# A change to a kernel

A Trainium2 kernel in raw Bass. Each change is traced through the code before it is run; then its result is given, and at the end why.

## The inputs

From the reference program:

~~~python
kernel_name = 'mk_decoder_preln_d2_seqx_r4_bdb4b0'
~~~

The reference program's inputs, by name, type and shape:

~~~text
x: float32 [32, 128, 256]
ctx_1024: float32 [32, 128, 256]
L0_attn_Wq: float32 [256, 256]
L0_attn_bq: float32 [256]
L0_attn_Wk: float32 [256, 256]
L0_attn_bk: float32 [256]
L0_attn_Wv: float32 [256, 256]
L0_attn_bv: float32 [256]
L0_xattn_W_Q: float32 [16, 256, 16]
L0_xattn_W_K: float32 [16, 256, 16]
L0_xattn_W_V: float32 [16, 256, 16]
L0_xattn_g_w: float32 [256, 256]
L0_xattn_g_b: float32 [256]
L0_xattn_out_w: float32 [256, 256]
L0_xattn_out_b: float32 [256]
L0_ffn_Wg: float32 [256, 8]
L0_ffn_W1: float32 [8, 256, 512]
L0_ffn_W2: float32 [8, 256, 512]
L0_ffn_W3: float32 [8, 512, 256]
L1_attn_omega_proj_w: float32 [2016, 256]
L1_attn_omega_proj_b: float32 [2016]
L1_attn_omega_out_w: float32 [256, 64]
L1_attn_omega_out_b: float32 [256]
L1_attn_vq_proj_in_w: float32 [64, 256]
L1_attn_vq_proj_in_b: float32 [64]
L1_attn_vq_proj_out_w: float32 [256, 64]
L1_attn_vq_proj_out_b: float32 [256]
L1_attn_codebook: float32 [64, 64]
L1_attn_omega_mix: float32 []
L1_attn_vq_mix: float32 []
L1_attn_norm_w: float32 [256]
L1_xattn_Wq: float32 [256, 256]
L1_xattn_bq: float32 [256]
L1_xattn_Wk: float32 [256, 16]
L1_xattn_bk: float32 [16]
L1_xattn_Wv: float32 [256, 16]
L1_xattn_bv: float32 [16]
L1_ffn_routing_W: float32 [8, 256]
L1_ffn_expert_bias: float32 [8]
L1_ffn_sW1: float32 [256, 128]
L1_ffn_sb1: float32 [128]
L1_ffn_sW2: float32 [128, 256]
L1_ffn_sb2: float32 [256]
L1_ffn_rW1: float32 [8, 256, 128]
L1_ffn_rb1: float32 [8, 128]
L1_ffn_rW2: float32 [8, 128, 256]
L1_ffn_rb2: float32 [8, 256]
~~~

## The kernel

This version passes the check below. Parts that the changes do not touch are left out, as marked.

~~~python
import concourse.bass as bass
from concourse import mybir
from contextlib import ExitStack
f32 = mybir.dt.float32
f16 = mybir.dt.float16
bf16 = mybir.dt.bfloat16
i32 = mybir.dt.int32
u32 = mybir.dt.uint32
ALU = mybir.AluOpType
ACT = mybir.ActivationFunctionType
AX = mybir.AxisListType.X
B, S, D = 32, 128, 256
# ... lines 13 to 15 left out
GT = GB * S
NG = B // GB
LN_EPS = 1e-5
E = 8
ONES = 32
TERMS = ((0, 0), (0, 1), (1, 0))
NH, HD = 16, 16
# ... lines 23 to 42 left out
class RowStats:
# ... lines 44 to 49 left out
    def run(self, dve, X, g):
# ... lines 51 to 54 left out
        dve.tensor_tensor(self.apart[:, :], mean_e, mean_o, ALU.subtract).then_inc(self.summed, 1)
# ... lines 56 to 64 left out
class Front:
    def __init__(self, c, X, ident, power, turn, used, kept=None):
# ... lines 67 to 70 left out
        if kept is None:
# ... lines 72 to 84 left out
    def row(self, g, b):
        return self.xn[:, b, :] if self.kept is None else self.kept[:, g * GB + b, :]
    def norm(self, dve, g, first=False):
# ... lines 88 to 90 left out
        for b in range(GB):
            dve.tensor_scalar(self.row(g, b), self.X[:, g * GB + b, :], self.rs.mean[:, b:b + 1],
                              self.rstd[:, b:b + 1], ALU.subtract, ALU.mult).then_inc(self.xn_done, 1)
# ... lines 94 to 106 left out
    def low(self, dve, g):
        dve.wait_ge(self.xh_done, g + 1)
        dve.tensor_tensor(self.xl[:, :, :], self.turn[:, :, :], self.xh[:, :, :], ALU.subtract)\
           .then_inc(self.xl_done, 1)
# ... lines 111 to 135 left out
class SplitHeld:
# ... lines 137 to 145 left out
    def low(self, dve, which=None):
        for n in which or range(self.count):
            dve.wait_ge(self.high_done, n + 1)
            dve.scalar_tensor_tensor(self.parts[n][1], self.views[n], self.factor, self.parts[n][0],
                                     ALU.mult, ALU.subtract).then_inc(self.low_done, 1)
class SplitLoaded:
    WIDE, RING = 2048, 2
    def __init__(self, c, area, jobs):
# ... lines 154 to 160 left out
        self.loaded = [c.sem(f"loaded{i}") for i in range(self.RING)]
        self.high_done, self.low_done = c.sem("high_done"), c.sem("low_done")
    def stage(self, n):
        at = n % self.RING * self.WIDE
        return self.area[:, at:at + self.pieces[n][0].shape[1]]
    def load(self, sp):
        for n, (src, hi, lo, factor) in enumerate(self.pieces):
            if n >= self.RING:
                sp.wait_ge(self.low_done, n - self.RING + 1)
            sp.dma_start(self.stage(n), src).then_inc(self.loaded[n % self.RING], 16)
    def high(self, act):
        for n, (src, hi, lo, factor) in enumerate(self.pieces):
            act.wait_ge(self.loaded[n % self.RING], 16 * (n // self.RING + 1))
            act.activation(hi, self.stage(n), ACT.Copy, scale=factor).then_inc(self.high_done, 1)
    def low(self, dve):
        for n, (src, hi, lo, factor) in enumerate(self.pieces):
            dve.wait_ge(self.high_done, n + 1)
            dve.scalar_tensor_tensor(lo, self.stage(n), factor, hi, ALU.mult, ALU.subtract).then_inc(self.low_done, 1)
# ... lines 179 to 195 left out
def softmax_attention(nc, sems, X, ident, power, A, ahead):
    SCALE = 16.0
    with ExitStack() as scope:
# ... lines 199 to 218 left out
        ex = {n: c.sb(f"{n}exp", [P, DC, GT]) for n in "kv"}
# ... lines 220 to 228 left out
        kv = {(n, w): c.sem(f"{n}_{w}") for n in "kv" for w in ("max", "maxb", "dif", "exp", "sum", "rec")}
# ... lines 230 to 236 left out
        with nc.Block() as block:
# ... lines 238 to 246 left out
            def _(pe):
# ... lines 248 to 260 left out
                def main(g, first, nxt):
# ... lines 262 to 279 left out
                    if nxt is not None:
                        fr.transpose(pe, nxt)
                    pe.wait_ge(kv["k", "exp"], g + 1)
                    for b in range(GB):
                        t = slice(b * S, (b + 1) * S)
                        for dc in range(DC):
                            last = pe.matmul(pB[:, 0, t], ex["k"][:, dc, t], qT[:, dc, t], start=(dc == 0), stop=(dc == DC - 1))
                    last.then_inc(s["attended"], 1)
                    if nxt is not None:
# ... lines 289 to 294 left out
                    if nxt is not None:
# ... lines 296 to 305 left out
            def _(dve):
                def difference(n, g, psum8):
# ... lines 308 to 315 left out
                    for m in range(DC):
                        dve.scalar_tensor_tensor(eight(dif[n])[:, m * GB:(m + 1) * GB, :], psum8[:, m * GB:(m + 1) * GB, :],
                                                 bkvs[:, at, m:m + 1], spread(mb[n][:, m * GB:(m + 1) * GB], S),
                                                 ALU.add, ALU.subtract).then_inc(kv[n, "dif"], 1)
                def invert_sum(n, g):
                    dve.wait_ge(kv[n, "exp"], g + 1)
                    dve.tensor_reduce(sm[n][:, :], eight(ex[n]), AX, ALU.add).then_inc(kv[n, "sum"], 1)
                    dve.wait_ge(kv[n, "sum"], g + 1)
                    dve.reciprocal(rs[n][:, :], sm[n][:, :]).then_inc(kv[n, "rec"], 1)
                def main(g, first, nxt):
# ... lines 326 to 331 left out
                    if nxt is not None:
                        fr.stats(dve, nxt)
                    invert_sum("k", g)
                    if nxt is not None:
# ... lines 336 to 343 left out
                    if nxt is not None:
                        fr.low(dve, nxt)
# ... lines 346 to 351 left out
                    if nxt is not None:
# ... lines 353 to 358 left out
                split.low(dve)
                fr.low(dve, 0)
# ... lines 361 to 367 left out
            def _(act):
                def exps(g):
                    for n in "vk":
                        act.wait_ge(kv[n, "dif"], g * 2 + 2)
                        act.activation(ex[n][:, :, :], dif[n][:, :, :], ACT.Exp, scale=1.0 / SCALE)\
                           .then_inc(kv[n, "exp"], 1)
                def main(g, first, nxt):
# ... lines 375 to 380 left out
                    if nxt is not None:
# ... lines 382 to 384 left out
                    if nxt is not None:
# ... lines 386 to 395 left out
            def _(pool):
                def main(g, first, nxt):
                    pool.wait_ge(kv["v", "rec"], g + 1)
                    pool.tensor_tensor(eight(vn), eight(ex["v"]), spread(rs["v"][:, :], S), ALU.mult)\
                        .then_inc(s["vn_done"], 1)
                    if nxt is not None:
# ... lines 402 to 407 left out
class Router:
# ... lines 409 to 419 left out
    def low(self, dve, g):
        fr = self.fr
        dve.wait_ge(fr.xh_done, g + 1)
        dve.tensor_tensor(self.XL[:, :, bass.ds(g * GT, GT)], fr.turn[:, :, :], self.XH[:, :, bass.ds(g * GT, GT)],
                          ALU.subtract).then_inc(fr.xl_done, 1)
    def engines(self, block):
# ... lines 426 to 454 left out
        def _(dve):
            fr.stats(dve, 0)
            fr.norm(dve, 0, first=True)
            self.split.low(dve, [0])
            with dve.Fori(0, NG - 1) as g:
                fr.stats(dve, g + 1)
                fr.norm(dve, g + 1)
                self.low(dve, g)
            self.low(dve, NG - 1)
            self.split.low(dve, range(1, self.split.count))
# ... lines 465 to 493 left out
class Shares:
# ... lines 495 to 503 left out
    def cut(self, dve, share, s, wait):
        dve.tensor_copy(self.parts[:, :, 0, :], share[:, :, :]).then_inc(s, 1)
        wait(1)
        dve.tensor_tensor(self.left1[:, :, :], share[:, :, :], self.parts[:, :, 0, :], ALU.subtract).then_inc(s, 1)
# ... lines 508 to 510 left out
        dve.tensor_tensor(self.left2[:, :, :], self.left1[:, :, :], self.parts[:, :, 1, :], ALU.subtract).then_inc(s, 1)
# ... lines 512 to 570 left out
def moe_swiglu(nc, sems, X, ident, power, A, ahead):
# ... lines 572 to 575 left out
    with ExitStack() as scope:
        c = Core(nc, scope, sems, "m_")
        owner = c.sb("owner", [P, TILES], i32)
        with ExitStack() as inner:
# ... lines 580 to 590 left out
            with ExitStack() as moving:
# ... lines 592 to 594 left out
                with nc.Block() as block:
                    block.sync(split.load)
                    block.scalar(split.high)
                    block.vector(split.low)
# ... lines 599 to 610 left out
def route(nc, r, sems, X, ident, power, A, Wg, split, SCALE, rowsN, slot, part, owner):
    lower = r.sb("lower", [P, E * E])
    before, ones = r.sb("before", [P, P], f16), r.sb("ones", [P, P], f16)
# ... lines 614 to 620 left out
    with nc.Block() as block:
# ... lines 622 to 646 left out
        def _(dve):
            fr.stats(dve, 0)
            fr.norm(dve, 0, first=True)
            split.low(dve)
            with dve.Fori(0, NG - 1) as g:
                fr.stats(dve, g + 1)
                fr.norm(dve, g + 1)
                fr.low(dve, g)
            fr.low(dve, NG - 1)
    big = "lg low ex kept share first second at picked".split()
    lg, low, ex, kept, share, first, second, at, picked = (r.sb(n, [P, B, E]) for n in big)
# ... lines 658 to 666 left out
    with nc.Block() as block:
        @block.vector
        def _(dve):
# ... lines 670 to 675 left out
            dve.tensor_tensor(low[:, :, :], lg[:, :, :], spread(top[:, :], E), ALU.subtract).then_inc(low_done, 1)
# ... lines 677 to 679 left out
            step(dve.tensor_tensor(second[:, :, :], chosen[:, :, :], first[:, :, :], ALU.subtract))
# ... lines 681 to 698 left out
            step(dve.tensor_tensor(kept[:, :, :], ex[:, :, :], chosen[:, :, :], ALU.mult))
# ... lines 700 to 706 left out
        def _(act):
            act.wait_ge(low_done, 1)
            act.activation(ex[:, :, :], low[:, :, :], ACT.Exp).then_inc(exp_done, 1)
# ... lines 710 to 718 left out
def expert_tiles(nc, c, area, ident, W1, W2, W3, SCALE, HC, owner, rows, results):
# ... lines 720 to 733 left out
    with nc.Block() as block:
# ... lines 735 to 859 left out
        def _(dve):
            def low(n, p):
                dve.wait_ge(xh_done, n + 1)
                dve.tensor_tensor(xl[p][:, :, :], turn[:, :, :], xh[p][:, :, :], ALU.subtract).then_inc(xl_done, 1)
# ... lines 864 to 872 left out
            def hidden_low(n, half):
                dve.wait_ge(hh_done, 2 * n + half + 1)
                dve.tensor_tensor(hl[half][:, :, :], h[half][:, :, :], hh[half][:, :, :], ALU.subtract)\
                   .then_inc(hl_done, 1)
            def step(n, k, p, age):
                gate(n, 0, age == 0)
                hidden_low(n, 0)
                if not starts(n, TILES - 1):
                    low(n + 1, 1 - p)
                gate(n, 1, age == 0)
                hidden_low(n, 1)
            low(0, 0)
# ... lines 885 to 891 left out
def retention(nc, sems, X, ident, power, A, ahead):
# ... lines 893 to 896 left out
    with ExitStack() as scope:
# ... lines 898 to 902 left out
        names = ("q_projected qs_projected k_projected ks_projected v_projected gate_projected q1 q2 qr qh ql qm k1 k2 "
                 "kT kh kl qm_act qm_pool vh vl gz gate scored masked simh siml0 siml1 retained kept mu_sum mu centred squared var_sum var sd "
                 "rstd normed gated gated_turned gh gl out_projected bias_added x_done ctx_in ctx_h ctx_l "
# ... lines 906 to 917 left out
        vh, vl = (c.sb(n, [P, GB, D], f16) for n in ("vh", "vl"))
# ... lines 919 to 933 left out
        def loop(eng, main):
            main(0, True, 1)
            with eng.Fori(1, NG - 1) as g:
# ... lines 937 to 940 left out
        with nc.Block() as block:
            @block.sync
            def _(sp):
# ... lines 944 to 951 left out
                with sp.Fori(1, NG) as g:
                    sp.wait_ge(s["ctx_l"], g)
                    sp.dma_start(cf[:, :, :], A["ctxT"][:, :, bass.ds(g * GT, GT)]).then_inc(s["ctx_in"], 16)
            @block.tensor
            def _(pe):
                def score(g, i, first):
# ... lines 958 to 966 left out
                    last.then_inc(s["scored"], 1)
                def retain(g, i):
                    b, dc = i // 2, i % 2
                    pe.wait_ge(s[f"siml{i % 2}"], g * GB + i // 2 + 1)
                    for h in range(HB):
                        e = slice((dc * HB + h) * HD, (dc * HB + h + 1) * HD)
                        for n, (x, y) in enumerate(TERMS):
                            last = pe.matmul(pA4[:, b, e], (simh, siml)[x][dc][:, h, :], (vh, vl)[y][:, b, e],
# ... lines 975 to 987 left out
                def main(g, first, nxt):
                    pe.wait_ge(fr.xl_done, g + 1)
                    pe.wait_ge(s["ctx_l"], g + 1)
                    x, ctx = (fr.xh, fr.xl), (ch, cl)
                    for n, ps, m, done, free in (("Q", pA, x, "q_projected", ("kept", 0)),
                                                 ("Qs", pB, x, "qs_projected", ("x_done", -1)),
                                                 ("K", pA, ctx, "k_projected", ("q1", 1)),
# ... lines 995 to 1007 left out
                    last.then_inc(s["v_projected"], 1)
# ... lines 1009 to 1012 left out
                    pe.wait_ge(s["kl"], g + 1)
# ... lines 1014 to 1018 left out
                    pe.wait_ge(s["vl"], g + 1)
                    for i in range(2, 2 * GB):
# ... lines 1021 to 1025 left out
                        if i == 5 and nxt is not None:
# ... lines 1027 to 1031 left out
                        if i == 7 and not first:
                            if nxt is not None:
# ... lines 1034 to 1044 left out
            def _(dve):
                def mask(g, i, first):
                    dc = i % 2
                    dve.wait_ge(s["scored"], half(g, i) + 1)
# ... lines 1049 to 1052 left out
                def sim_low(g, i):
                    dve.wait_ge(s["simh"], half(g, i) + 1)
                    dve.tensor_tensor(siml[1][:, :, :], sim[1][:, :, :], simh[1][:, :, :], ALU.subtract)\
                       .then_inc(s["siml1"], 1)
                def centre(g):
# ... lines 1058 to 1062 left out
                    dve.tensor_tensor(kept[:, :, :], kept[:, :, :], spread(mu[:, :], HD), ALU.subtract)\
# ... lines 1064 to 1073 left out
                def low_gated(g):
                    dve.wait_ge(s["gh"], g + 1)
                    dve.tensor_tensor(gl[:, :, :], pB[:, :, :], gh[:, :, :], ALU.subtract).then_inc(s["gl"], 1)
# ... lines 1077 to 1081 left out
                def main(g, first, nxt):
                    dve.wait_ge(s["q_projected"], g + 1)
# ... lines 1084 to 1092 left out
                    dve.wait_ge(s["k_projected"], g + 1)
# ... lines 1094 to 1099 left out
                    dve.wait_ge(s["qh"], g + 1)
                    dve.tensor_tensor(qs[1][:, :, :], qr[:, :, :], qs[0][:, :, :], ALU.subtract).then_inc(s["ql"], 1)
                    dve.wait_ge(s["ql"], g + 1)
# ... lines 1103 to 1105 left out
                    dve.wait_ge(s["vh"], g + 1)
                    dve.tensor_tensor(vl[:, :, :], pA4, vh[:, :, :], ALU.subtract).then_inc(s["vl"], 1)
# ... lines 1108 to 1117 left out
                    if nxt is not None:
# ... lines 1119 to 1124 left out
                    if nxt is not None:
# ... lines 1126 to 1128 left out
                    if nxt is not None:
                        fr.low(dve, nxt)
# ... lines 1131 to 1139 left out
                split.low(dve)
                dve.wait_ge(s["tables_in"], 16 * 8)
                fr.low(dve, 0)
# ... lines 1143 to 1146 left out
            def _(act):
                def context_high(g):
                    act.wait_ge(s["ctx_in"], g * 16 + 16)
                    if not starts(g, 0):
                        act.wait_ge(s["v_projected"], g)
                    act.activation(ch[:, :, :], cf[:, :, :], ACT.Copy).then_inc(s["ctx_h"], 1)
# ... lines 1153 to 1161 left out
                def main(g, first, nxt):
# ... lines 1163 to 1165 left out
                    act.activation(qs[0][:, :, :], qr[:, :, :], ACT.Copy).then_inc(s["qh"], 1)
                    act.wait_ge(s["qh"], g + 1)
# ... lines 1168 to 1171 left out
                    if not first:
                        act.wait_ge(s["scored"], half(g, 0))
                    act.activation(ks[0][:, :, :], kT[:, :, :], ACT.Copy).then_inc(s["kh"], 1)
                    act.wait_ge(s["v_projected"], g + 1)
                    act.activation(vh[:, :, :], pA4, ACT.Copy).then_inc(s["vh"], 1)
# ... lines 1177 to 1180 left out
                    if nxt is not None:
# ... lines 1182 to 1186 left out
                    if nxt is not None:
# ... lines 1188 to 1206 left out
            def _(pool):
                def context_low(g):
                    pool.wait_ge(s["ctx_h"], g + 1)
                    pool.tensor_tensor(cl[:, :, :], cf[:, :, :], ch[:, :, :], ALU.subtract).then_inc(s["ctx_l"], 1)
# ... lines 1211 to 1214 left out
                def main(g, first, nxt):
                    pool.wait_ge(s["qh"], g + 1)
                    for t, h in masks["pool"][:2]:
                        mask(t, h)
                    pool.wait_ge(s["kh"], g + 1)
                    pool.tensor_tensor(ks[1][:, :, :], kT[:, :, :], ks[0][:, :, :], ALU.subtract).then_inc(s["kl"], 1)
                    pool.wait_ge(s["ql"], g + 1)
                    for t, h in masks["pool"][2:]:
                        mask(t, h)
                    for i in range(0, 2 * GB, 2):
                        pool.wait_ge(s["simh"], half(g, i) + 1)
                        pool.tensor_tensor(siml[0][:, :, :], sim[0][:, :, :], simh[0][:, :, :], ALU.subtract)\
# ... lines 1227 to 1231 left out
                        if i == 2 and nxt is not None:
# ... lines 1233 to 1247 left out
def shape_tables():
# ... lines 1249 to 1263 left out
    gammas = 1.0 - np.exp(np.linspace(np.log(1.0 / 32.0), np.log(1.0 / 512.0), NH)).astype(f)
# ... lines 1265 to 1274 left out
def lie_rotation(nc, sems, X, ident, power, A, ahead):
    SCALE = 16.0
    with ExitStack() as scope:
# ... lines 1278 to 1291 left out
        with ExitStack() as inner:
# ... lines 1293 to 1299 left out
            names = "rstd xn xn_kept meant turned high low ones first_added second_added".split()
            s = {n: r.sem(n + "_done") for n in names}
            with nc.Block() as block:
# ... lines 1303 to 1317 left out
                def _(dve):
# ... lines 1319 to 1321 left out
                    def norm(g, early):
# ... lines 1323 to 1338 left out
                        for b in range(GB):
                            dve.tensor_scalar(xn[:, u, b, :], X[:, g * GB + b, :], rs.mean[:, b:b + 1], rstd[:, b:b + 1],
                                              ALU.subtract, ALU.mult).then_inc(s["xn"], 1)
                    def low(g):
                        rows = slice(g * GT, (g + 1) * GT)
                        dve.wait_ge(s["high"], g + 1)
                        dve.tensor_tensor(hT[1][0:LD, rows], pT[0:LD, g % 2, :], hT[0][0:LD, rows], ALU.subtract)\
                           .then_inc(s["low"], 1)
                    norm(0, True)
                    for g in range(1, NG):
                        norm(g, g < 2)
                        low(g - 1)
                    low(NG - 1)
# ... lines 1352 to 1369 left out
                def _(pe):
                    pe.wait_ge(s["ones"], 3)
                    def group(g, u, early):
                        pe.wait_ge(s["xn"], g * GB + GB)
                        if not early:
                            pe.wait_ge(s["low"], g - 1)
# ... lines 1376 to 1398 left out
        with ExitStack() as inner:
# ... lines 1400 to 1419 left out
            with nc.Block() as block:
# ... lines 1421 to 1476 left out
                def _(dve):
# ... lines 1478 to 1513 left out
                    step(dve.tensor_tensor(v["dif"][:, :], p2[0:B, 1024:1024 + LD], v["vq"][:, :], ALU.subtract))
# ... lines 1515 to 1524 left out
                    step(dve.scalar_tensor_tensor(shift_part[1][:, :], shift[:, :], SCALE, shift_part[0][:, :],
                                                  ALU.mult, ALU.subtract))
# ... lines 1527 to 1531 left out
                    step(dve.scalar_tensor_tensor(g1[:, :, :], m2[:, :, :], -0.5, om[:, :, :], ALU.mult, ALU.subtract))
# ... lines 1533 to 1536 left out
                    for q in range(B // 8):
                        dve.wait_ge(split_high, q + 1)
                        step(dve.scalar_tensor_tensor(pb[1][0:LD, q * 8:(q + 1) * 8, :].rearrange("p b d -> p (b d)"),
                                                      (p1, p2)[q % 2][0:LD, :], mix_scaled[:, 0:1],
                                                      pb[0][0:LD, q * 8:(q + 1) * 8, :].rearrange("p b d -> p (b d)"),
                                                      ALU.mult, ALU.subtract), settle=False)
# ... lines 1543 to 1549 left out
        with ExitStack() as inner:
# ... lines 1551 to 1558 left out
            with nc.Block() as block:
                def twos(eng, group):
                    group(0, 0, True)
                    group(1, 1, True)
                    with eng.Fori(2, NG - 1, 2) as g:
# ... lines 1564 to 1636 left out
                        invert(2 * i + 2, 0, False)
                        add(2 * i + 1, 1)
                        invert(2 * i + 3, 1, False)
                        add(2 * i + 2, 0)
                    add(NG - 1, 1)
def one_key_attention(nc, sems, X, ident, power, A, ahead):
    SCALE = 256.0
    ATT = 1.0 / float(D) ** 0.5
    SLOTS = D // HD
    UNIT = 4
    UNITS = GB * NH // UNIT
    KEPT = 3
    RING = 6
    LAG = 4
    KEY_ROWS, SHIFT = 3 * HD, 3 * HD
    VCOL = D + P
    turns = {}
    order = []
    for i in range(-1, NG):
        for u in range(UNITS):
            if i + 1 < NG:
                order.append(("unit", i + 1, u))
            if u == 1 and i >= 0:
                order.append(("turn", i, 1))
            if u == 9 and i + 1 < NG:
                order.append(("turn", i + 1, 0))
    for n, key in enumerate(order):
        turns[key] = n
    with ExitStack() as scope:
        c = Core(nc, scope, sems, "q_")
        Wq = [c.sb(f"wq{t}", [P, DC, D], f16) for t in range(2)]
        Wk = [c.sb(f"wk{t}", [P, DC, P], f16) for t in range(2)]
        Wv = [c.sb(f"wv{t}", [P, DC, HD], f16) for t in range(2)]
        split = SplitHeld(c, ahead, "mqa", [Wq, Wk, Wv], SCALE)
        pP = c.ps("pP", [P, 2, 512])
# ... lines 1672 to 1678 stand in the diff
        q_stored = [c.sem(f"q_stored{i}") for i in range(2)]
        q_loaded = [c.sem(f"q_loaded{i}") for i in range(KEPT)]
        cleared = [c.sem(f"cleared{i}") for i in range(KEPT)]
        m_placed = [c.sem(f"m_placed{i}") for i in range(2)]
        fr = Front(c, X, ident, power, pP, (s["q_projected"], 1))
        cf = [c.sb(f"ctx{i}", [P, DC, GT]) for i in range(2)]
        ch, cl = (c.sb(n, [P, DC, GT], f16) for n in ("ch", "cl"))
        width = VCOL + HD
        bias = c.sb("bias", [ONES + 1, width])
        bias16 = c.sb("bias16", [ONES + 1, width], f16)
        rows = c.sb("bias_rows", [P, width], f16)
        ones = c.sb("ones", [P, GT], f16)
        natural = c.sb("natural", [P, P])
        qhl = [c.sb(f"qhl{i}", [P, 2, DC, GT], f16) for i in range(2)]
        Q = [c.sb(f"Q{i}", [P, SLOTS, GB, S], f16) for i in range(KEPT)]
        K = [c.sb(f"K{i}", [P, GT], f16) for i in range(KEPT)]
        KM = [c.sb(f"KM{i}", [P, GT], f16) for i in range(2)]
        vs = [[c.sb(f"vs{t}{i}", [P, GB, HD + 1], f16) for i in range(KEPT)] for t in range(2)]
        mx = c.sb("mx", [P, GB * SLOTS])
        mrow = [c.sb(f"mrow{i}", [2 * SLOTS, S], f16) for i in range(2)]
        ex = [c.sb(f"ex{i}", [P, UNIT * S]) for i in range(3)]
        ph = [c.sb(f"ph{i}", [P, UNIT * S], f16) for i in range(RING)]
        pl = [c.sb(f"pl{i}", [P, UNIT * S], f16) for i in range(RING)]
        rec = c.sb("rec", [P, 2, NH])
# ... lines 1703 to 1708 stand in the diff
                    run(i, u)
        def lagged(i, u, lag):
            n = i * UNITS + u - lag
            return n if 0 <= n < NG * UNITS else None
        with nc.Block() as block:
            @block.sync
            def _(sp):
                def load_context(g):
                    if g >= 2:
                        sp.wait_ge(s["ctx_l"], g - 1)
                    sp.dma_start(cf[g % 2][:, :, :], A["ctxT"][:, :, g * GT:(g + 1) * GT]).then_inc(ctx_in[g % 2], 16)
                def store_q(g):
                    sp.wait_ge(s["qh"], DC * (g + 1))
                    sp.wait_ge(s["ql"], DC * (g + 1))
                    if g >= 2:
                        sp.wait_ge(q_loaded[(g - 2) % KEPT], 48 * ((g - 2) // KEPT + 1))
                    sp.dma_start(A["q_bounce"][g % 2].rearrange("l (a p) n -> p l a n", p=P), qhl[g % 2][:, :, :, :])\
                      .then_inc(q_stored[g % 2], 16)
                def load_q(g):
                    sp.wait_ge(q_stored[g % 2], 16 * (g // 2 + 1))
                    if g >= KEPT:
                        sp.wait_ge(s["scores"], (g - KEPT + 1) * UNITS)
                    for at, part in enumerate((0, 1, 0)):
                        sp.dma_start(Q[g % KEPT][at * HD:(at + 1) * HD, :, :, :].rearrange("e c b t -> e c (b t)"),
                                     A["q_bounce"][g % 2, part].rearrange("(c e) n -> e c n", e=HD))\
                          .then_inc(q_loaded[g % KEPT], 16)
                def place_maxima(g, half):
                    sp.wait_ge(s["taken"], turns["turn", g, half] + 1)
                    for j in range(2):
                        sp.dma_start(Q[g % KEPT][SHIFT:SHIFT + 1, :, 2 * half + j, :],
                                     mrow[half][j * SLOTS:(j + 1) * SLOTS, :]).then_inc(m_placed[half], 16)
                for at in (0, ONES):
                    sp.dma_start(bias[at:at + 1, :], A["L1_xattn_b"]).then_inc(s["bias_in"], 16)
                sp.dma_start(natural[:, :], A["natural"]).then_inc(s["bias_in"], 16)
                load_context(0)
# ... lines 1744 to 1763 left out
            def _(pe):
# ... lines 1765 to 1772 left out
                def turn_rows(g):
                    if g > 0:
                        pe.wait_ge(s["kl"], g)
                        pe.wait_ge(s["vl"], g)
# ... lines 1777 to 1784 left out
                def project_q(g):
# ... lines 1786 to 1790 left out
                    last.then_inc(s["q_projected"], 1)
                def project_kv(g):
                    pe.wait_ge(s["ctx_l"], g + 1)
                    pe.wait_ge(s["ql"], DC * (g + 1))
                    bias_then(pP[:, 0, :], rows[:, D:D + P], ones[:, :])
                    weighted(pP[:, 0, :], Wk, slice(0, P), (ch, cl)).then_inc(s["k_projected"], 1)
# ... lines 1797 to 1802 left out
                                             stop=(n == len(steps) - 1))
                    last.then_inc(s["v_projected"], 1)
                def free_turn(n):
                    if n >= 2:
                        pe.wait_ge(s["taken"], n - 1)
                    return pS[n % 2]
                def measure(g, u):
                    if u == 0:
                        if g < KEPT:
                            pe.wait_ge(cleared[g], 16)
                        pe.wait_ge(q_loaded[g % KEPT], 48 * (g // KEPT + 1))
                        pe.wait_ge(s["km"], g + 1)
                    b, at = u // 4, UNIT * (u % 4)
                    to = free_turn(turns["unit", g, u])
                    for j in range(UNIT):
                        last = pe.matmul(to[:, j, :], Q[g % KEPT][:, at + j, b, :], KM[g % 2][:, keys(b)], start=True,
                                         stop=True)
                    last.then_inc(s["scored"], 1)
                def turn_maxima(g, half):
                    to = free_turn(turns["turn", g, half])
                    pe.wait_ge(s["taken"], turns["unit", g, 8 * half + 7] + 1)
                    pe.transpose(to[0:2 * SLOTS, 0, :], mx[:, half * 2 * SLOTS:(half + 1) * 2 * SLOTS], ident[:, :])\
                        .then_inc(s["scored"], 1)
                def score(g, u):
                    n = g * UNITS + u
                    if u in (0, 8):
                        pe.wait_ge(m_placed[u // 8], 32 * (g + 1))
                    if u == 0:
                        pe.wait_ge(s["kl"], g + 1)
                    if n >= 2:
                        pe.wait_ge(s["exp"], n - 1)
                    b, h = u // 4, 4 * (u % 4)
                    still = K[g % KEPT][:, keys(b)]
                    moving = Q[g % KEPT][:, :, b, HEAD_ROWS * h:HEAD_ROWS * (h + 4)].rearrange("p c (h r) -> p h c r", h=4)
                    pe.matmul(pE[n % 2][:, :], still, moving, start=True, stop=True).then_inc(s["scores"], 1)
# ... lines 1838 to 1844 stand in the diff
                        pe.wait_ge(s["out"], n // 4 - 1)
                    for j in range(UNIT):
                        h = 4 * (u % 4) + j
                        for m, (x, y) in enumerate(TERMS):
                            last = pe.matmul(pO[b % 2][:, h * (HD + 1):(h + 1) * (HD + 1)],
                                             (ph, pl)[x][n % RING][:, j * S:(j + 1) * S], vs[y][g % KEPT][:, b, :],
                                             start=(m == 0), stop=(m == 2))
                    last.then_inc(s["weighed"], 1)
                def step(i, u):
                    if 0 <= i < NG:
                        score(i, u)
                    if 0 <= i + 1 < NG:
                        measure(i + 1, u)
                    if u == 1 and i >= 0:
                        turn_maxima(i, 1)
                    if u == 9 and 0 <= i + 1 < NG:
                        turn_maxima(i + 1, 0)
                    n = lagged(i, u, LAG)
                    if n is not None:
                        weigh(n)
                    if i + 2 < NG:
                        if u == 3:
                            turn_rows(i + 2)
                        if u == 6:
                            if i == -2:
                                pe.wait_ge(s["constant"], 2)
                                pe.wait_ge(s["bias_low"], 1)
                                pe.wait_ge(split.low_done, split.count)
                            project_q(i + 2)
                        if u == 8:
                            project_kv(i + 2)
                each_step(step)
                for n in range(NG * UNITS - LAG, NG * UNITS):
                    weigh(n)
            @block.vector
            def _(dve):
                def maximum(g, u):
                    n = turns["unit", g, u]
                    at = u // 4 * SLOTS + UNIT * (u % 4)
                    dve.wait_ge(s["scored"], n + 1)
                    dve.tensor_reduce(mx[:, at:at + UNIT], pS[n % 2][:, :, :], AX, ALU.max).then_inc(s["taken"], 1)
                def negate(g, half):
                    n = turns["turn", g, half]
                    dve.wait_ge(s["scored"], n + 1)
                    if g > 0:
                        dve.wait_ge(m_placed[half], 32 * g)
                    dve.tensor_scalar(mrow[half][:, :], pS[n % 2][0:2 * SLOTS, 0, :], -1.0 / HD, None, ALU.mult)\
                       .then_inc(s["taken"], 1)
                def finish(n):
                    m = n // 4
                    o = pO[m % 2][:, 0:NH * (HD + 1)].rearrange("p (h e) -> p h e", e=HD + 1)
                    dve.wait_ge(s["weighed"], n + 1)
                    if m >= 2:
                        dve.wait_ge(s["out"], m - 1)
                    dve.reciprocal(rec[:, m % 2, :], o[:, :, HD]).then_inc(s["rec"], 1)
                    dve.wait_ge(s["rec"], m + 1)
                    if m >= 2:
                        dve.wait_ge(s["x_done"], m - 1)
                    dve.tensor_tensor(out[:, m % 2, :, :], o[:, :, 0:HD], spread(rec[:, m % 2, :], HD), ALU.mult)\
                       .then_inc(s["out"], 1)
                def q_low(g):
                    if g >= 2:
                        dve.wait_ge(q_stored[g % 2], 16 * (g // 2))
                    for a in range(DC):
                        dve.wait_ge(s["qh"], DC * g + a + 1)
                        dve.scalar_tensor_tensor(qhl[g % 2][:, 1, a, :], pP[:, a, :], 1.0 / SCALE, qhl[g % 2][:, 0, a, :],
                                                 ALU.mult, ALU.subtract).then_inc(s["ql"], 1)
                def k_low(g):
                    lo = slice(2 * HD, 3 * HD)
                    dve.wait_ge(s["kh"], g + 1)
                    dve.scalar_tensor_tensor(K[g % KEPT][lo, :], pP[lo, 0, :], 1.0 / SCALE, K[g % KEPT][lo, :],
                                             ALU.mult, ALU.subtract).then_inc(s["kl"], 1)
                    dve.wait_ge(s["kl"], g + 1)
                    if g >= 2:
                        dve.wait_ge(s["scored"], turns["unit", g - 2, UNITS - 1] + 1)
                    dve.tensor_copy(KM[g % 2][0:KEY_ROWS, :], K[g % KEPT][0:KEY_ROWS, :]).then_inc(s["km"], 1)
                def v_low(g):
                    dve.wait_ge(s["vh"], g + 1)
# ... lines 1923 to 1929 stand in the diff
                        negate(i, 1)
                    if u == 9 and 0 <= i + 1 < NG:
                        negate(i + 1, 0)
                    n = lagged(i, u, LAG + 1)
                    if n is not None and n % 4 == 3:
                        finish(n)
                    if i + 2 < NG:
                        g = i + 2
                        if u == 0:
                            fr.stats(dve, g)
                        if u == 2:
                            fr.norm(dve, g, first=(g == 0))
                            if g == 0:
                                split.low(dve)
                                dve.wait_ge(s["bias_high"], 2)
                                dve.scalar_tensor_tensor(rows[ONES:ONES + 1, :], bias[ONES:ONES + 1, :], SCALE,
                                                         bias16[ONES:ONES + 1, :], ALU.mult, ALU.subtract)\
                                   .then_inc(s["bias_low"], 1)
                        if u == 5:
                            fr.low(dve, g)
                        if u == 7:
                            q_low(g)
                        if u == 10:
                            k_low(g)
                            v_low(g)
                for t in KM:
                    dve.memset(t[:, :], 0.0).then_inc(s["made"], 1)
                dve.memset(rows[:, :], 0.0).then_inc(s["constant"], 1)
                dve.memset(ones[:, :], 1.0).then_inc(s["constant"], 1)
                for i in range(KEPT):
                    dve.memset(vs[0][i][:, :, HD:HD + 1], 1.0).then_inc(s["made"], 1)
                    dve.memset(vs[1][i][:, :, HD:HD + 1], 0.0).then_inc(s["made"], 1)
                dve.wait_ge(s["made"], 2 + 2 * KEPT)
                each_step(step)
                finish(NG * UNITS - 5)
                finish(NG * UNITS - 1)
            @block.scalar
            def _(act):
                def context_high(g):
                    act.wait_ge(ctx_in[g % 2], 16 * (g // 2 + 1))
                    if g > 0:
                        act.wait_ge(s["v_projected"], g)
                    act.activation(ch[:, :, :], cf[g % 2][:, :, :], ACT.Copy).then_inc(s["ctx_h"], 1)
                def q_high(g):
                    act.wait_ge(s["q_projected"], g + 1)
                    if g >= 2:
                        act.wait_ge(q_stored[g % 2], 16 * (g // 2))
                    for a in range(DC):
                        act.activation(qhl[g % 2][:, 0, a, :], pP[:, a, :], ACT.Copy, scale=1.0 / SCALE)\
                           .then_inc(s["qh"], 1)
                def k_high(g):
                    act.wait_ge(s["k_projected"], g + 1)
                    if g >= KEPT:
                        act.wait_ge(s["scores"], (g - KEPT + 1) * UNITS)
                    act.activation(K[g % KEPT][:, :], pP[:, 0, :], ACT.Copy, scale=1.0 / SCALE).then_inc(s["kh"], 1)
                def v_high(g):
                    act.wait_ge(s["v_projected"], g + 1)
                    if g >= KEPT:
                        act.wait_ge(s["weighed"], (g - KEPT + 1) * UNITS)
                    act.activation(vs[0][g % KEPT][:, :, 0:HD],
                                   pP[:, 1, 0:GB * HD].rearrange("p (b e) -> p b e", e=HD), ACT.Copy,
                                   scale=1.0 / SCALE).then_inc(s["vh"], 1)
                def exp(g, u):
# ... lines 1993 to 1999 stand in the diff
                    if n >= RING:
                        act.wait_ge(s["weighed"], n - RING + 1)
                    act.activation(ph[n % RING][:, :], ex[n % 3][:, :], ACT.Copy).then_inc(s["ph"], 1)
                def step(i, u):
                    if 0 <= i < NG:
                        exp(i, u)
                    n = lagged(i, u, 1)
                    if n is not None:
                        high(n)
                    if i + 2 < NG:
                        g = i + 2
                        if u == 2:
                            context_high(g)
                        if u == 4:
                            fr.high(act, g, first=(g == 0))
                        if u == 6:
                            q_high(g)
                        if u == 9:
                            k_high(g)
                            v_high(g)
                nc.scalar.preload_act_table(ACT.Exp)
                split.high(act)
                act.wait_ge(s["bias_in"], 48)
                act.wait_ge(s["constant"], 1)
                act.activation(rows[0:1, :], bias[0:1, :], ACT.Copy, scale=SCALE).then_inc(s["bias_high"], 1)
                act.activation(bias16[ONES:ONES + 1, :], bias[ONES:ONES + 1, :], ACT.Copy, scale=SCALE)\
                   .then_inc(s["bias_high"], 1)
                each_step(step)
                high(NG * UNITS - 1)
            @block.gpsimd
            def _(pool):
                def context_low(g):
                    pool.wait_ge(s["ctx_h"], g + 1)
                    pool.tensor_tensor(cl[:, :, :], cf[g % 2][:, :, :], ch[:, :, :], ALU.subtract)\
                        .then_inc(s["ctx_l"], 1)
# ... lines 2035 to 2041 stand in the diff
                    pool.tensor_tensor(row, row, out[:, m % 2, :, :].rearrange("p h e -> p (h e)"), ALU.add)\
                        .then_inc(s["x_done"], 1)
                def step(i, u):
# ... lines 2045 to 2051 stand in the diff
                    n = lagged(i, u, LAG + 2)
                    if n is not None and n % 4 == 3:
                        add(n // 4)
                each_step(step)
                low(NG * UNITS - 1)
                add(NG * GB - 2)
                add(NG * GB - 1)
def moe_silu(nc, sems, X, ident, power, A, ahead):
    SCALE = 256.0
    N = E + 1
    RING = 3
    with ExitStack() as scope:
        c = Core(nc, scope, sems, "s_")
        XH, XL = c.sb("XH", [P, DC, B * S], f16), c.sb("XL", [P, DC, B * S], f16)
        cfT = c.sb("cfT", [P, B * S], f16)
        ident16 = c.sb("ident16", [P, P], f16)
        lower = c.sb("lower", [P, E * E])
        select = c.sb("select", [P, E, P], f16)
        constants(nc, sems, ident, ident16, lower, select, cfT, "const2_")
        W1 = [c.sb(f"w1{t}", [P, N, DC, P], f16) for t in range(2)]
        W2 = [c.sb(f"w2{t}", [P, N, D], f16) for t in range(2)]
        Wg = [c.sb(f"wg{t}", [P, DC, E], f16) for t in range(2)]
        b2 = [c.sb(f"b2{t}", [P, D], f16) for t in range(2)]
        b1 = c.sb("b1", [P, N])
        eb = c.sb("eb", [P, E])
        bias_in = c.sem("bias_in")
        split = SplitHeld(c, ahead, "moe_silu", [Wg, W1, W2, b2], SCALE)
        with ExitStack() as inner:
            r = Core(nc, inner, sems, "sr_")
            route = Router(r, X, ident, power, XH, XL, Wg, split)
            shares = Shares(r, cfT, ident16)
            lg, ab, ex, u, um, ln, lnt, quo, l1p, pos, sp, act_ = (
                r.sb(n, [P, B, E]) for n in ("lg", "ab", "ex", "u", "um", "ln", "lnt", "quo", "l1p", "pos", "sp", "act"))
            share = r.sb("share", [P, B, E])
# ... lines 2086 to 2092 left out
            with nc.Block() as block:
                @block.vector
                def _(dve):
# ... lines 2096 to 2105 left out
                    dve.tensor_scalar(u[:, :, :], ex[:, :, :], 1.0, None, ALU.add).then_inc(s, 1)
# ... lines 2107 to 2115 left out
                    dve.tensor_tensor(l1p[:, :, :], l1p[:, :, :], ex[:, :, :], ALU.mult).then_inc(s, 1)
# ... lines 2117 to 2127 left out
                def _(act):
                    act.wait_ge(s, 2)
                    act.activation(ex[:, :, :], ab[:, :, :], ACT.Exp, scale=-1.0).then_inc(a_done, 1)
# ... lines 2131 to 2137 left out
        pU = [c.ps(f"pU{i}", [P, GT]) for i in range(RING)]
        pC = [c.ps(f"pC{i}", [P, GT]) for i in range(RING)]
        pY = c.ps("pY", [P, GB, D])
        h, hc = ([c.sb(f"{n}{i}", [P, GT]) for i in range(RING)] for n in ("h", "hc"))
        hh, hl = ([c.sb(f"{n}{i}", [P, GT], f16) for i in range(RING)] for n in ("hh", "hl"))
        u_done, spread_done, h_done, hc_done, hh_done, hl_done, down_done, y_added = (
            c.sem(n) for n in "u_done spread_done h_done hc_done hh_done hl_done down_done y_added".split())
        def run(eng, group, tail):
            group(0, True)
            with eng.Fori(1, NG) as g:
                group(g, False)
            tail()
        with nc.Block() as block:
            @block.tensor
            def _(pe):
                def down(g, j):
# ... lines 2154 to 2157 left out
                    for b in range(GB):
# ... lines 2159 to 2162 left out
                        for x, y in TERMS:
                            last = pe.matmul(pY[:, b, :], (hh, hl)[x][j % RING][:, b * S:(b + 1) * S], W2[y][:, j, :],
                                             start=False, stop=False, skip_group_check=True)
                    last.then_inc(down_done, 1)
                def group(g, first):
                    for j in range(N):
                        if j >= RING or not first:
                            pe.wait_ge(h_done, g * N + j - RING + 1)
                            pe.wait_ge(hc_done, g * N + j - RING + 1)
                        steps = [(dc, x, y) for dc in range(DC) for x, y in TERMS]
                        for n, (dc, x, y) in enumerate(steps):
                            last = pe.matmul(pU[j % RING][:, :], W1[x][:, j, dc, :], (XH, XL)[y][:, dc, bass.ds(g * GT, GT)],
                                             start=(n == 0), stop=(n == len(steps) - 1))
                        last.then_inc(u_done, 1)
                        if j > 0:
                            pe.matmul(pC[j % RING][:, :], select[:, j - 1, :], cfT[:, bass.ds(g * GT, GT)], start=True,
# ... lines 2179 to 2188 left out
            def _(act):
                def high(g, j):
                    k = g * N + j
                    act.wait_ge(hc_done, k + 1)
                    if not (starts(g, 0) and j < RING):
                        act.wait_ge(down_done, k - RING + 1)
                    act.activation(hh[j % RING][:, :], hc[j % RING][:, :], ACT.Copy).then_inc(hh_done, 1)
                def group(g, first):
                    for j in range(N):
                        act.wait_ge(u_done, g * N + j + 1)
                        if j >= RING or not first:
                            act.wait_ge(hc_done, g * N + j - RING + 1)
                        act.activation(h[j % RING][:, :], pU[j % RING][:, :], ACT.Silu, bias=b1[:, j:j + 1],
# ... lines 2202 to 2209 left out
            def _(dve):
                def low(g, j):
                    k = g * N + j
                    dve.wait_ge(hh_done, k + 1)
                    dve.tensor_tensor(hl[j % RING][:, :], hc[j % RING][:, :], hh[j % RING][:, :], ALU.subtract)\
                       .then_inc(hl_done, 1)
# ... lines 2216 to 2219 left out
                def group(g, first):
                    for j in range(N):
                        dve.wait_ge(h_done, g * N + j + 1)
                        if j >= RING or not first:
                            dve.wait_ge(hl_done, g * N + j - RING + 1)
                        if j == 0:
                            dve.tensor_copy(hc[0][:, :], h[0][:, :]).then_inc(hc_done, 1)
                        else:
                            dve.wait_ge(spread_done, g * (N - 1) + j)
                            dve.tensor_tensor(hc[j % RING][:, :], h[j % RING][:, :], pC[j % RING][:, :], ALU.mult)\
                               .then_inc(hc_done, 1)
                        if j > 0:
                            low(g, j - 1)
                        elif not first:
                            low(g - 1, N - 1)
                        if j == 1 and not first:
                            take(g - 1)
                def tail():
                    low(NG - 1, N - 1)
# ... lines 2239 to 2371 left out
~~~

## The check

Each version is built for the chip and then run in the instruction-level simulator with its race detector on. The run must end, and the outputs must be finite and agree with the reference within bounds. A version can fail by a data race, a semaphore race, a deadlock, NaN or inf, wrong values, a read of memory that it has not written, or a refusal by the build. The simulator fills memory that was never written with NaN and refuses most reads of bytes that still belong to an earlier tile.

## Change 1, to the kernel above

~~~diff
--- before.py
+++ after.py
@@ -1672,7 +1672,7 @@
         pS = [c.ps(f"pS{i}", [P, UNIT, S]) for i in range(2)]
         pE = [c.ps(f"pE{i}", [P, UNIT * S]) for i in range(2)]
         pO = [c.ps(f"pO{i}", [P, 512]) for i in range(2)]
-        names = ("q_projected k_projected v_projected qh ql kh kl km vh vl ctx_h ctx_l scored taken scores exp ph pl "
+        names = ("q_projected k_projected v_projected qh ql kh kl km vh vl ctx_h ctx_l scored taken scores exp ph pl_pool pl_dve "
                  "weighed rec out x_done bias_in bias_high bias_low constant made").split()
         s = {n: c.sem(n + "_done") for n in names}
         ctx_in = [c.sem(f"ctx_in{i}") for i in range(2)]
@@ -1703,6 +1703,13 @@
         out = c.sb("out", [P, 2, NH, HD])
         def keys(b):
             return slice(b * S, (b + 1) * S)
+        def by_dve(n):
+            return n % 4 == 2
+        def wait_low(eng, n):
+            if by_dve(n):
+                eng.wait_ge(s["pl_dve"], n // 4 + 1)
+            else:
+                eng.wait_ge(s["pl_pool"], n - (n + 1) // 4 + 1)
         def each_step(run):
             for i in range(-2, NG):
                 for u in range(UNITS):
@@ -1838,7 +1845,7 @@
                 def weigh(n):
                     g, u = n // UNITS, n % UNITS
                     b = u // 4
-                    pe.wait_ge(s["pl"], n + 1)
+                    wait_low(pe, n)
                     if u == 0:
                         pe.wait_ge(s["vl"], g + 1)
                     if u % 4 == 0 and n >= 8:
@@ -1923,7 +1930,14 @@
                     dve.scalar_tensor_tensor(vs[1][g % KEPT][:, :, 0:HD],
                                              pP[:, 1, 0:GB * HD].rearrange("p (b e) -> p b e", e=HD), 1.0 / SCALE,
                                              vs[0][g % KEPT][:, :, 0:HD], ALU.mult, ALU.subtract).then_inc(s["vl"], 1)
+                def low(n):
+                    dve.wait_ge(s["ph"], n + 1)
+                    dve.tensor_tensor(pl[n % RING][:, :], ex[n % 3][:, :], ph[n % RING][:, :], ALU.subtract)\
+                       .then_inc(s["pl_dve"], 1)
                 def step(i, u):
+                    n = lagged(i, u, 2)
+                    if n is not None and by_dve(n):
+                        low(n)
                     if 0 <= i + 1 < NG:
                         maximum(i + 1, u)
                     if u == 1 and i >= 0:
@@ -1993,7 +2007,7 @@
                     n = g * UNITS + u
                     act.wait_ge(s["scores"], n + 1)
                     if n >= 3:
-                        act.wait_ge(s["pl"], n - 2)
+                        wait_low(act, n - 3)
                     act.activation(ex[n % 3][:, :], pE[n % 2][:, :], ACT.Exp, scale=ATT).then_inc(s["exp"], 1)
                 def high(n):
                     act.wait_ge(s["exp"], n + 1)
@@ -2035,7 +2049,7 @@
                 def low(n):
                     pool.wait_ge(s["ph"], n + 1)
                     pool.tensor_tensor(pl[n % RING][:, :], ex[n % 3][:, :], ph[n % RING][:, :], ALU.subtract)\
-                        .then_inc(s["pl"], 1)
+                        .then_inc(s["pl_pool"], 1)
                 def add(m):
                     pool.wait_ge(s["out"], m + 1)
                     row = X[:, m, :]
@@ -2045,7 +2059,7 @@
                     if i + 2 < NG and u == 1:
                         fr.power_of_var(pool, i + 2)
                     n = lagged(i, u, 1)
-                    if n is not None:
+                    if n is not None and not by_dve(n):
                         low(n)
                     if i + 2 < NG and u == 3:
                         context_low(i + 2)
~~~

### Trace

1. The diff, hunk by hunk.
 - Names: semaphore `pl` is replaced by `pl_pool` and `pl_dve`.
 - Helpers: `by_dve(n)` is true for `n % 4 == 2`, and `wait_low` picks one of the two semaphores and a count.
 - PE `weigh`: `wait_ge(s["pl"], n + 1)` becomes `wait_low(pe, n)`.
 - Vector: a new `low(n)` reads `ex[n % 3]` and `ph[n % RING]`, writes `pl[n % RING]` and increments `pl_dve`. It is called at the head of `step` with lag 2.
 - Scalar `exp`: the wait becomes `wait_low(act, n - 3)`.
 - Pool `low`: it increments `pl_pool`.
 - Pool `step`: units with `by_dve` are skipped, and the lag stays 1.

2. Names. Does anything still use `s["pl"]` in this function? The printed users were `weigh`, `exp` and the pool's `low`, and all three are rewritten. Both new names are in the `names` string, so `s` holds them. The unprinted lines 1744 to 1763, 1765 to 1772 and the other gaps cannot be read, and nothing printed points to a use there. The semaphore count grows by one. The total cannot be formed from the printed parts.

3. The count in `wait_low`. Pool increments come for n = 0, 1, 3, 4, 5, 7, 8 and so on. The formula is `n - (n + 1) // 4 + 1`.
 - n=0 gives 1, n=1 gives 2.
 - n=3 gives 3-1+1 = 3, matching lows 0, 1, 3.
 - n=4 gives 4, n=5 gives 5.
 - n=7 gives 7-2+1 = 6, matching 0, 1, 3, 4, 5, 7.
 The vector side gives n=2 → 1, n=6 → 2, n=10 → 3, which are the right ordinals. Each semaphore has one incrementing engine, so no foreign increment can meet a wait. The arithmetic is exact.

4. Legality of the new instruction. `pl`, `ex` and `ph` are all `c.sb` tensors [P, 512], starting at partition 0. Two SBUF inputs in the same start quadrant avoid the hazard that the Trainium skill describes for vector instructions with inputs in different quadrants. There is no PSUM operand, so no bank is involved. The dtypes (f32 minus f16 into f16) are those of the pool's form, and the file already uses this shape on the vector engine, as in `hidden_low`.

5. Is the read of `ex` and `ph` ordered? `dve.wait_ge(s["ph"], n + 1)` follows `high(n)`, which itself waited for `exp` at n+1. For n=2, `ex[2]` was written by `exp(2)` and `ph[2]` by `high(2)`, both before the wait is met.
 Is `ex[2]` overwritten too soon? `exp(5)` calls `wait_low(act, 2)`, so it waits for `pl_dve` ≥ 1, the very increment of `low(2)`. That closes the reuse.
 `ph[2]` is next written by `high(8)`, which waits for `weighed` ≥ 3. `weigh(2)` comes after `wait_low(pe, 2)`. This closes too.

6. Is the write of `pl[n % RING]` ordered? For n=6 the slot is 0. Its former writer was the pool's `low(0)` and its reader was `weigh(0)`. `high(6)` waits for `weighed` ≥ 1, and the vector waits for `ph` ≥ 7, so both are behind. For n=10, slot 4, `weighed` ≥ 5 covers `weigh(4)`. Splitting writers between engines opens no race here, because the chain goes through PE.

7. Can the new wait at the head of the vector's step make a cycle mid-run? Take linear step t = i*16+u (UNITS is 16 with GB = 4, consistent with `8 * half + 7` and four values of b). The vector at t waits for `ph` of unit t-2, which the scalar engine issues in its step t-1 after `exp(t-1)`. That needs `score(t-1)` at the head of PE step t-1 and `wait_low(act, t-4)`. PE steps up to t-2 need `taken` only from `maximum`/`negate` of vector steps up to t-2, already issued ahead. `weigh` in those steps reaches at most unit t-6. No cycle appears in the middle.

8. The ends of the loops. `each_step` runs i from -2 to NG-1, u from 0 to 15. NG = 32/4 = 8, so there are 128 units, n = 0..127. First trips: at i=0, u=4 the lag of 2 gives n=2, and `low(2)` is issued. A step with i<0 gives a negative n and None. The last step, i=7, u=15, gives lag 2: n = 127-2 = 125. 125 % 4 is 1, so nothing is issued. The last unit issued by the vector's `step` is n=122, at t=124.
 Units with n % 4 == 2 are 2, 6, ..., 122, 126. Who makes `low(126)`? Lag 2 would reach it at t=128, which does not exist.

9. The tails. After `each_step(step)` the vector engine has only `finish(NG * UNITS - 5)` and `finish(NG * UNITS - 1)`, and the diff adds nothing there. The pool at t=127, lag 1, has n=126, but `not by_dve(126)` is false since 126 % 4 == 2. The pool's tail is `low(NG * UNITS - 1)`, that is 127. So no engine computes `low(126)`. The count of `pl_dve` ends at 31 (units 2 to 122).

10. Who waits for it? PE after its steps runs `weigh(n)` for n = 124..127. `weigh(124)` waits for `pl_pool` ≥ 124-31+1 = 94, which the pool reaches. `weigh(125)` asks for 95, also reached. `weigh(126)` calls `wait_low(pe, 126)`: `pl_dve` ≥ 126//4+1 = 32, against a final value of 31. PE stops for ever. `weighed` stays at 126. The vector's `finish(127)` waits for `weighed` ≥ 128 and stops. `out` never reaches 32, and the pool's `add(31)` stops as well.
 The conclusion does not depend on NG: NG*UNITS is a multiple of 4, so the unit two before the end is always of the vector's class and always beyond lag 2.

11. Does something earlier fail? `exp(127)` waits for `wait_low(act, 124)`, satisfied. `high(127)` needs `weighed` ≥ 122, satisfied. `finish(123)` needs `weighed` ≥ 124, satisfied. Nothing reads the missing slot `pl[0]`, since PE blocks before its read, so neither stale values nor NaN come first.

12. Weighing. Counts, races and operand rules close. The one fault is the undrained vector lag: 32 increments awaited, 31 made, on every schedule. The forecast is a hang near the end of the attention block.

Verdict before the run: it deadlocks (chance of passing: 2 in 100).

### Result

The version deadlocked.

~~~text
DeadlockException: Deadlock detected!
simulate(): machine quiescent with 41 timeline(s) still parked — deadlock:
  core 0 I-10661: parked on SemWait { wait: SyncWait { sync_type: semaphore, id: 126, ant_name: Some("q_pl_dve_done"), wait_mode: sem_ge_imm, wait_value: Some(32), wait_reg: None }, receive_overhead_ns: 29 }
  core 0 I
~~~

## Trying a fix

Steps 9 and 10 found this fault: the printed wait on `q_pl_dve_done` for 32 is that of `weigh(126)`, one above the 31 increments made. The message is cut after its first parked line. The vector tail has to issue unit `NG * UNITS - 2`.

~~~diff
--- before.py
+++ after.py
@@ -1976,4 +1976,5 @@
                 dve.wait_ge(s["made"], 2 + 2 * KEPT)
                 each_step(step)
+                low(NG * UNITS - 2)
                 finish(NG * UNITS - 5)
                 finish(NG * UNITS - 1)
~~~

The added `low(126)` makes the 32nd `pl_dve` increment. It waits for `ph` at 127, from `high(126)`, which needs `weighed` at 121. `weigh(120)` needs `out` at 29, and `finish(115)` supplies that inside the vector's steps, so standing before `finish(123)` adds no cycle. `weighed` at 121 also frees `pl[0]`. The remaining risk is a race or a later fault that the deadlock hid; the recounted waits show none. Chance of passing: 93 in 100.

The patched version passed the check.

The pass confirms that the vector tail lacked one unit and that `low(126)` ahead of `finish(123)` closes no cycle in the simulator; the patched version was not run on a chip. The patch cures the fault: it supplies the missing increment together with the low part that `weigh(126)` reads. It adds no wait outside that call and gives up no part of the change. The printed code shows no other tail to mend.

## Why change 1 failed

A `wait_ge` above the total of all increments is never met; the rule comes from the code's own counts. Before the change the pool made every low part at lag 1, so the one unit left after its steps was 127, which its tail `low(NG * UNITS - 1)` makes. A chip would hang too: the Trainium skill's page "Debugging Trainium Hangs" lists unsatisfiable semaphore waits as a cause (not run).

The trace in hindsight. The forecast before the first run was right: the version deadlocked. Steps 8 to 10 decided it, and they hold. Recounted: `pl_pool` 94 and 95 for units 124 and 125, and `weighed` left at 126. Step 7 rests on left-out lines for GB = 4; the awaited count agrees with 128 units. Its check for cycles follows `taken` and the `ph`/`exp` chain, and does not walk PE's waits on `out`, `ql`, `kl` and `vl`. The patched version's pass settles that doubt for the simulator, along with the unprinted uses of `pl` in step 2 and the semaphore total.

To carry over. When part of a software-pipelined loop's work moves to another engine, at whatever lag, list the last units that the loop reaches there and check that this engine's tail issues each unit left over; then compare the final increment count with the largest wait.
